# A change to a kernel

A Trainium2 kernel in raw Bass. Each change is traced through the code before it is run; then its result is given, and at the end why.

## The inputs

From the reference program:

~~~python
kernel_name = 'mk_conv_seq_d2_conv_nchw384_r2_5b8438'
~~~

The reference program's inputs, by name, type and shape:

~~~text
x: float32 [16, 192, 56, 56]
L0_conv_pw_w: float32 [192, 192]
L0_conv_pw_g: float32 [192]
L0_conv_pw_b: float32 [192]
L0_conv_pw_m: float32 [192]
L0_conv_pw_v: float32 [192]
L0_conv_dwk_w: float32 [192, 1, 13, 13]
L0_conv_dwk_g: float32 [192]
L0_conv_dwk_b: float32 [192]
L0_conv_dwk_m: float32 [192]
L0_conv_dwk_v: float32 [192]
L0_conv_dw1_w: float32 [192]
L0_conv_dw1_g: float32 [192]
L0_conv_dw1_b: float32 [192]
L0_conv_dw1_m: float32 [192]
L0_conv_dw1_v: float32 [192]
L1_conv_ln1_g: float32 [192]
L1_conv_ln1_b: float32 [192]
L1_conv_ln2_g: float32 [192]
L1_conv_ln2_b: float32 [192]
L1_conv_gamma1: float32 [192]
L1_conv_gamma2: float32 [192]
L1_conv_att_alpha: float32 [4]
L1_conv_att_w1: float32 [192, 1, 1, 1]
L1_conv_att_w3: float32 [192, 1, 3, 3]
L1_conv_att_w5: float32 [192, 1, 5, 5]
L1_conv_att_wk: float32 [192, 192]
L1_conv_att_wv: float32 [192, 192]
L1_conv_att_wr: float32 [192, 192]
L1_conv_att_wo: float32 [192, 192]
L1_conv_sp_decay: float32 [2, 192]
L1_conv_sp_first: float32 [2, 192]
L1_conv_ffn_alpha: float32 [4]
L1_conv_ffn_w1: float32 [192, 1, 1, 1]
L1_conv_ffn_w3: float32 [192, 1, 3, 3]
L1_conv_ffn_w5: float32 [192, 1, 5, 5]
L1_conv_ffn_wk: float32 [768, 192]
L1_conv_ffn_wv: float32 [192, 768]
L1_conv_ffn_wr: float32 [192, 192]
~~~

## The kernel

This version passes the check below. Parts that the changes do not touch are left out, as marked.

~~~python
from contextlib import ExitStack
import concourse.bass as bass
from concourse import mybir
F32 = mybir.dt.float32
F32R = mybir.dt.float32r
ALU = mybir.AluOpType
ACT = mybir.ActivationFunctionType
AX_X = mybir.AxisListType.X
C = 192
W = 56
HW = W * W
CT = 96
KT = C // CT
HID = 4 * C
HT = HID // 128
G = 8
NG = C // G
PJ = W // 2
K13, K5, K3 = 13, 5, 3
PITCH = 62
PXC = 2 * W
PXP = PITCH + W
JC = 4
NCH = PJ // JC
TC = JC * PXC
NQ = NCH
# ... lines 27 to 29 left out
RING = 4
QT = HW // NQ
# ... lines 32 to 40 left out
def band(k):
    dmax = (k // 2 + 1) // 2
    centre = 2 * PITCH * dmax + PXP - 1
    return dmax, centre, 2 * centre + 2, 2 * PITCH * 2 * dmax + PXP
def free(ap, pattern, offset=0):
    return bass.AP(ap.tensor, ap.offset + offset, [list(ap.ap[0])] + pattern)
def dram(t, offset, pattern):
    return bass.AP(t.tensor, offset, pattern)
def taps_view(ap, k, centre):
    return free(ap, [[PITCH, k], [1, k]], centre - (k // 2) * (PITCH + 1))
# ... lines 51 to 57 left out
class Mem:
    def __init__(self, nc, ctx):
        self.nc, self.ctx = nc, ctx
    def sb(self, name, shape, dt=F32):
        return self.ctx.enter_context(self.nc.sbuf_tensor(name, shape, dt))
    def ps(self, name, shape=(128, 512)):
        return self.ctx.enter_context(self.nc.psum_tensor(name, list(shape), F32))
    def sem(self, name):
        return self.ctx.enter_context(self.nc.semaphore(name))
def pair_batch(t, B, b, offset=None):
    row = B * G * PJ
    return dram(t, b * G * PJ if offset is None else offset, [[row, PXC], [PXC * row, NG], [1, G * PJ]])
# ... lines 70 to 72 left out
def copy_pairs(eng, to, of, signal):
    for r in range(2):
        tile, rest = slice(r * PITCH, r * PITCH + W), r * W
        part = []
        for ap in (to, of):
            dims = [list(d) for d in ap.ap]
            if dims[0][1] == PXP:
# ... lines 80 to 85 left out
def prepare(nc, ins, keep, wpw, shift_pw, f13_d, f5a_d, f5f_d, bias_d):
    with ExitStack() as ctx:
# ... lines 88 to 115 left out
        def _(sp):
            n = 0
            vecs = ins["vecs"]
            for dst, src in [
# ... lines 120 to 122 left out
                (keep.ident[:, :], ins["ident"]),
                (wpw[:, :, :], ins["pw_wt"].rearrange("(k p) n -> p k n", p=CT)),
                *[(keep.wkvr[:, :, o, :], ins["att_wt"][o].rearrange("(k p) n -> p k n", p=CT))
                  for o in range(3)],
                (keep.wo[:, :, :], ins["att_wot"].rearrange("(k p) n -> p k n", p=CT)),
# ... lines 128 to 134 left out
            ]:
                sp.dma_start(dst, src).then_inc(loads, 16)
# ... lines 137 to 139 left out
        def _(dve):
# ... lines 141 to 150 left out
            link(dve.tensor_scalar_mul(keep.decay[:, :, :], colv[:, :, V["dec0"]:V["dec0"] + 2], 1.0 / HW))
            dve.scalar_tensor_tensor(uw[:, :, :], colv[:, :, V["first0"]:V["first0"] + 2], 1.0 / HW,
                                     keep.decay[:, :, :], ALU.mult, ALU.add).then_inc(var_ready, 1)
# ... lines 154 to 160 left out
            for k in range(KT):
                link(dve.tensor_mul(wpw[:, k, :], wpw[:, k, :], sc[0:CT, 0, :]))
                own = wpw[:, k, k * CT:(k + 1) * CT]
                link(dve.tensor_add(own, own, keep.ident[0:CT, 0:CT]))
                link(dve.tensor_mul(keep.wo[:, k, :], keep.wo[:, k, :], bcv[0:CT, V["gamma1"], :]))
# ... lines 166 to 168 left out
            for k in range(KT):
                link(dve.tensor_scalar(taps_view(f13[:, k, :], K13, c13),
                                       dwk[:, k, :].rearrange("p (a b) -> p a b", a=K13),
                                       cs[:, k, 1:2], None, ALU.mult))
                mid = f13[:, k, c13:c13 + 1]
                link(dve.tensor_add(mid, mid, c1[:, k:k + 1]))
            for s in range(2):
                a = [alph[:, 4 * s + n:4 * s + n + 1] for n in range(4)]
                for k in range(KT):
                    link(dve.tensor_scalar(taps_view(f5[:, s, k, :], K5, c5),
                                           w5[:, s, k, :].rearrange("p (a b) -> p a b", a=K5),
                                           a[3], None, ALU.mult))
                    inner = taps_view(f5[:, s, k, :], K3, c5)
                    link(dve.scalar_tensor_tensor(inner, w3[:, s, k, :].rearrange("p (a b) -> p a b", a=K3),
                                                  a[2], inner, ALU.mult, ALU.add))
                    mid = f5[:, s, k, c5:c5 + 1]
                    link(dve.scalar_tensor_tensor(mid, w1[:, s, k:k + 1], a[1], mid, ALU.mult, ALU.add))
                    link(dve.tensor_add(mid, mid, a[0]))
            dve.wait_ge(expo, 1)
            link(dve.tensor_scalar_add(keep.bonus[:, :, :], keep.bonus[:, :, :], -1.0))
            folds[0] = done[0]
        @block.scalar
        def _(act):
# ... lines 192 to 195 left out
            act.activation(keep.bonus[:, :, :], uw[:, :, :], ACT.Exp).then_inc(expo, 1)
# ... lines 197 to 202 left out
def pointwise(nc, B, x, wpw, shift_pw, xpw_d):
    with ExitStack() as ctx:
# ... lines 205 to 207 left out
        NB = 7
        ps = [m.ps(f"pw_ps{i}") for i in range(NB)]
# ... lines 210 to 227 left out
        def _(pe):
            with pe.Fori(0, B // 2) as i:
                for u in range(2):
                    pe.wait_ge(loaded[u], i * 16 + 16)
                    for jp in range(PAIRS):
                        pe.wait_ge(ps_free, i * (2 * PAIRS) + (u * PAIRS + jp + 1))
                        bank = ps[jp % NB]
                        for q in range(2):
                            j = 2 * jp + q
                            for k in range(KT):
                                mm = pe.matmul(bank[0:PXC, q * C:(q + 1) * C],
                                               xin[u][:, k, j * PXC:(j + 1) * PXC], wpw[:, k, :],
                                               start=(k == 0), stop=(k == KT - 1))
                        mm.then_inc(ps_ready, 1)
        @block.vector
        def _(dve):
            dve.sem_inc(ps_free, NB)
            with dve.Fori(0, B // 2) as i:
                for u in range(2):
                    dve.wait_ge(stored[u], i * 16 + 16)
                    for jp in range(PAIRS):
                        dve.wait_ge(ps_ready, i * (2 * PAIRS) + (u * PAIRS + jp + 1))
                        dve.tensor_tensor(
                            xp[u][:, :, 2 * jp:2 * jp + 2],
                            ps[jp % NB][0:PXC, 0:2 * C].rearrange("p (q c) -> p c q", q=2),
                            free(shift_pw[0:PXC, :], [[1, C], [0, 2]]), ALU.add).then_inc(ps_free, 1)
# ... lines 254 to 265 left out
def depthwise(nc, B, name, src, parts, k, f_d, dst, post, bias_d=None, norm=None, vecs=None,
# ... lines 267 to 269 left out
    assert N <= 512
    with ExitStack() as ctx:
        m = Mem(nc, ctx)
        wt = [m.sb(f"{name}_band{u}", [PXP, G, cols]) for u in range(2)]
        raw = [m.sb(f"{name}_in{u}", [PXP, B, G, PJ]) for u in range(2)]
        z = [m.sb(f"{name}_norm{u}", [PXP, B, G, PJ]) for u in range(2)] if norm else raw
        out = [m.sb(f"{name}_out{u}", [PXP, B, G, PJ]) for u in range(2)]
        col = [m.sb(f"{name}_cols{u}", [PXP, 2, G]) for u in range(2)]
        SLOTS = 4
        wp = [[m.sb(f"{name}_band{s}_part{n}", [PXP, cols]) for n in range(2)] for s in range(SLOTS)]
        zp = [[m.sb(f"{name}_in{s}_part{n}", [PXP, PJ, B]) for n in range(2)] for s in range(SLOTS)]
# ... lines 281 to 283 left out
        ps = [m.ps(f"{name}_ps{i}") for i in range(G)]
# ... lines 285 to 294 left out
        if stats and not norm:
            sq = m.sb(f"{name}_squares", [PXP, B, G, PJ])
            part = [m.sb(f"{name}_part{n}", [PXP, B, PJ]) for n in range(2)]
# ... lines 298 to 304 left out
        step_in = PITCH if parts == PXP else W
# ... lines 306 to 308 left out
        def rest_of_band(eng, i, n):
# ... lines 310 to 312 left out
            eng.tensor_tensor(rounded(p[1]), wt[u][0:parts, cc, :], p[0], ALU.subtract).then_inc(band_split, 1)
        @block.sync
        def _(sp):
            def place(g):
                return [g * (PXC * B * G * PJ), g * G, g * (G * length)]
            def load_input(at, u):
                whole = raw[u][:, :, :, :].rearrange("p b c j -> p (b c j)")
                group = dram(src, at[0], [[B * G * PJ, PXC], [1, B * G * PJ]])
# ... lines 321 to 324 left out
                if norm:
                    sp.dma_start(col[u][:, :, :], dram(vecs, at[1] + V[norm] * C, [[0, PXP], [C, 2], [1, G]])
                                 ).then_inc(in_loaded[u], 16)
                if bias_d is not None:
                    sp.dma_start(col[u][:, 0, :], dram(bias_d, at[1], [[0, PXP], [1, G]])
                                 ).then_inc(in_loaded[u], 16)
            def load_bands(at, u):
                for r in range(2):
                    sp.dma_start(wt[u][r * step_in:r * step_in + W, :, :],
                                 dram(f_d, at[2] + PITCH * r, [[1, W], [length, G], [1, cols]])
                                 ).then_inc(w_loaded[u], 16)
            sp.wait_ge(zeroed, 4 if parts == PXP else 2)
# ... lines 337 to 339 left out
            with sp.Fori(0, NG // 2 - 1) as i:
                for u in range(2):
                    at = [sp.snap(a) for a in place(i * 2 + (u + 2))]
                    if norm:
                        through = sp.snap(i * (2 * G) + G * (u + 1))
                        sp.wait_ge(z_ready, through)
                        load_input(at, u)
                        sp.wait_ge(band_split, through)
                    else:
                        sp.wait_ge(ps_free, i * (2 * G) + G * (u + 2))
                        load_input(at, u)
                    load_bands(at, u)
        @block.tensor
        def _(pe):
            pe.sem_inc(conv_done, BASE)
            with pe.Fori(0, NG // 2) as i:
                for n in range(2 * G):
# ... lines 357 to 361 left out
                    for d in order:
                        lo, hi = max(0, -d), min(PJ, PJ - d)
                        at = 2 * PITCH * (dmax - d if flipped else dmax + d)
                        mm = split_matmul(pe, ps[cc][0:PXP, lo * B:hi * B],
                                          [x[0:parts, at:at + PXP] for x in wp[n % SLOTS]],
                                          [flat(x)[0:parts, (lo + d) * B:(hi + d) * B] for x in zp[n % SLOTS]],
                                          d == 0, d == order[-1])
                    mm.then_inc(conv_done, 1)
        @block.gpsimd
        def _(pool):
            with pool.Fori(0, NG // 2) as i:
                for n in range(2 * G):
# ... lines 374 to 378 left out
                    pool.tensor_tensor(rounded(p[1][0:parts]), by_pair(z[u][0:parts, :, cc, :]), p[0][0:parts],
                                       ALU.subtract).then_inc(in_split, 1)
        @block.vector
        def _(dve):
            for u in range(2):
                dve.memset(wt[u][:, :, :], 0.0).then_inc(zeroed, 1)
                if parts == PXP:
                    dve.memset(raw[u][:, :, :, :], 0.0).then_inc(zeroed, 1)
            if norm:
                rs, ms = stats
                wide = lambda t: free(t, [[PJ, B], [0, G // 2], [1, PJ]])
# ... lines 390 to 401 left out
                def groups(i, last):
                    for n in range(2 * G):
# ... lines 404 to 407 left out
                        dve.tensor_scalar(v, v, col[u][:, 0, cc:cc + 1], col[u][:, 1, cc:cc + 1],
                                          ALU.mult, ALU.add).then_inc(z_ready, 1)
                        rest_of_band(dve, i, n)
                        if cc >= H and (n // G == 0 or not last):
# ... lines 412 to 418 left out
            elif stats:
# ... lines 420 to 424 left out
                with dve.Fori(0, NG // 2) as i:
                    for u in range(2):
                        dve.wait_ge(ps_free, i * (2 * G) + (G * (u + 2)))
                        dve.wait_ge(summed, i * 4 + (2 * u + 2))
                        dve.tensor_reduce(part[0][:, :, :], by_pixel(out[u]), AX_X, ALU.add).then_inc(reduced, 1)
# ... lines 430 to 433 left out
                        dve.tensor_reduce(part[1][:, :, :], by_pixel(sq), AX_X, ALU.add).then_inc(reduced, 1)
# ... lines 435 to 437 left out
        def _(act):
# ... lines 439 to 441 left out
            def round_parts(i, n):
# ... lines 443 to 447 left out
                act.activation(rounded(wp[n % SLOTS][0][0:parts, :]), wt[u][0:parts, cc, :], ACT.Copy
# ... lines 449 to 451 left out
                act.activation(rounded(zp[n % SLOTS][0][0:parts]), by_pair(z[u][0:parts, :, cc, :]), ACT.Copy
                               ).then_inc(rounded_done, 1)
            def groups(i, last):
                for n in range(2 * G):
                    u, cc, _, _ = channel(i, n)
                    if n + AHEAD < 2 * G or not last:
# ... lines 458 to 464 left out
                    p = ps[cc][0:PXP, 0:N].rearrange("p (j b) -> p b j", b=B)
                    if post == "gelu":
                        act.activation(o, p, ACT.Gelu, bias=col[u][:, 0, cc:cc + 1]).then_inc(ps_free, 1)
                    else:
                        act.activation(o, p, ACT.Copy).then_inc(ps_free, 1)
                    if cc == G - 1:
                        act.wait_ge(ps_free, i * (2 * G) + (G * (u + 2)))
                        copy_pairs(act, pair_group(dst, B, i * 2 + u),
# ... lines 473 to 481 left out
def norm_scales(nc, name, s1, s2, s1_d=None, s2_d=None):
    with ExitStack() as ctx:
# ... lines 484 to 491 left out
        if s1_d is not None:
# ... lines 493 to 498 left out
        def _(dve):
            if s1_d is not None:
# ... lines 501 to 507 left out
            dve.scalar_tensor_tensor(s2[:, :], s2[:, :], 1.0 / C, t[:, :], ALU.mult, ALU.subtract
                                     ).then_inc(step, 1)
            dve.wait_ge(step, 3)
            dve.tensor_scalar(s2[:, :], s2[:, :], 0.0, LN_EPS, ALU.max, ALU.add).then_inc(var_ready, 1)
            dve.wait_ge(root, 1)
            dve.reciprocal(s2[:, :], s2[:, :]).then_inc(step, 1)
            dve.wait_ge(step, 4)
            dve.tensor_mul(s1[:, :], s1[:, :], s2[:, :]).then_inc(step, 1)
        @block.scalar
        def _(act):
            act.wait_ge(var_ready, 1)
            act.activation(s2[:, :], s2[:, :], ACT.Sqrt).then_inc(root, 1)
def transposed(bank, reverse=False):
    s = -1 if reverse else 1
    return free(bank[0:CT, :], [[PXP, JC], [s * PITCH, 2], [s, W]], PXP - 1 if reverse else 0)
def by_pixel(ap):
    return ap.rearrange("p (j r w) -> p j r w", j=JC, r=2)
def attention(nc, B, keep, mix_d, y_d, tok_d, s1_d, s2_d):
    with ExitStack() as ctx:
        m = Mem(nc, ctx)
        X = m.sb("mix_pairs", [PXP, C, PJ])
        Y = m.sb("residual_pairs", [PXC, C, PJ])
        xT = m.sb("mixT", [CT, KT, HW])
        kS = m.sb("k_all", [CT, KT, HW])
        vS = m.sb("v_all", [CT, KT, HW])
        rS = m.sb("r_all", [CT, KT, HW])
        att = m.sb("gated_wkv", [CT, KT, HW])
# ... lines 535 to 542 stand in the diff
        pads = m.sem("gaps_cleared")
        zt_ready = m.sem("mixT_in_psum")
        xT_ready = m.sem("mixT_in_sbuf")
        un_ready = m.sem("projection_in_psum")
        un_read = m.sem("projection_evacuated")
        kt_done = m.sem("k_by_column_done")
        sr_done = m.sem("receptance_ready")
        g_done = m.sem("wkv_gated")
        out_ps_ready = m.sem("attention_out_in_psum")
        tok_done = m.sem("tok_done")
# ... lines 553 to 563 stand in the diff
        e_arg = m.sem("input_exponent_done")
        a_exp = m.sem("decay_factor_ready")
        e_exp = m.sem("input_factor_ready")
        ev_done = m.sem("input_times_v_done")
        p_done = m.sem("numerator_scan_done")
        q_done = m.sem("denominator_scan_done")
        n_done = m.sem("numerator_done")
        d_done = m.sem("denominator_done")
        ln_done = m.sem("denominator_logged")
        rec_done = m.sem("denominator_inverted")
        wkv_done = m.sem("wkv_divided")
        block = ctx.enter_context(nc.Block())
        UC = 3
        UT = UC * NCH
        ZT = KT * NCH
        class Tile:
            def __init__(self, i, m_):
                self.i, self.m, self.ct = i, m_, m_ % 2
            def at(self, per, offset=0):
                return self.i * (2 * per) + (self.m * per + offset)
            def image(self, per, offset=0):
                return self.i * per + (self.m // 2 * per + offset)
        class Image:
            def __init__(self, i):
                self.i = i
            def at(self, per, offset):
                return self.i * per + offset
        def need(eng, sem, value):
            if not isinstance(value, int) or value > 0:
                eng.wait_ge(sem, value)
        def at_superstep(i, m_, of):
            return isinstance(i, int) and (i, m_) == of
        FIRST, SECOND, LAST = (0, 0), (0, 1), (B - 1, 2)
        columns_at = [p for p in range(UNITS) if p not in ROWS_AT]
        class Unit:
            def __init__(self, i, m_, rows, q, position):
                self.i, self.m, self.rows, self.q, self.position = i, m_, rows, q, position
                self.tile = Tile(i, m_ if rows else m_ - 1)
                self.ct, self.way = self.tile.ct, 0 if rows else 1
# ... lines 603 to 608 stand in the diff
            if at_superstep(i, m_, FIRST):
                return [Unit(i, m_, True, q, NQ + q) for q in range(NQ)]
            if at_superstep(i, m_, LAST):
                return [Unit(i, m_, False, q, q) for q in range(NQ)]
            return [Unit(i, m_, True, ROWS_AT.index(p), p) if p in ROWS_AT
                    else Unit(i, m_, False, columns_at.index(p), p) for p in range(UNITS)]
        def stepped(i, m_):
            now = units_of(i, m_)
            old = [None] if at_superstep(i, m_, FIRST) else units_of(i, m_ - 1)[-1:]
            new = [None, None] if at_superstep(i, m_, LAST) else units_of(i, m_ + 1)[:2]
            line = old + now + new
            return [(line[n + 1], line[n], line[n + 2], line[n + 3]) for n in range(len(now))]
        def former(unit):
            if at_superstep(unit.i, unit.m, FIRST) or at_superstep(unit.i, unit.m, LAST):
                back = 1
            else:
                back = unit.position - (ROWS_AT if unit.rows else columns_at)[unit.q - 1]
            return (unit.slot - back) % RING, unit.count(back)
        def supersteps(eng, step):
            step(0, 0)
            step(0, 1)
            with eng.Fori(0, B - 1) as i:
                step(i, 2)
                step(i, 3, done=Image(i))
            step(B - 1, 2)
        def part_of(t, unit):
            if unit.rows:
                return t[:, unit.ct, unit.q * QT:(unit.q + 1) * QT].rearrange("p (a b) -> p a b", b=W)
            by_column = t[:, unit.ct, :].rearrange("p (r w) -> p w r", r=W)
            return by_column[:, unit.q * QW:(unit.q + 1) * QW, :]
        def grid(t):
            return t[:, 0:QT].rearrange("p (a b) -> p a b", b=W)
        @block.sync
        def _(sp):
            def load_x(b):
                copy_pairs(sp, by_group(X), pair_batch(mix_d, B, b), x_loaded)
            def load_y(b, offset=None):
                sp.dma_start(by_group(Y), pair_batch(y_d, B, b, offset)).then_inc(y_loaded, 16)
            def store(b, squares, stores):
                sp.wait_ge(sq_done, squares)
                sp.dma_start(pair_batch(tok_d, B, b), by_group(Y)).then_inc(stored, 16)
                for d, t in ((s1_d, s1), (s2_d, s2)):
                    sp.dma_start(dram(d, b * PJ, [[B * PJ, PXC], [1, PJ]]), t[:, :]).then_inc(stored, 16)
                sp.wait_ge(stored, stores)
            sp.wait_ge(pads, 1)
            load_x(0)
            load_y(0)
            sp.wait_ge(zt_ready, ZT)
            load_x(1)
            with sp.Fori(0, B - 2) as i:
                sp.wait_ge(zt_ready, i * ZT + 2 * ZT)
                load_x(i + 2)
                next_y = sp.snap((i + 1) * (G * PJ))
                marks = [sp.snap(i * n + a) for n, a in ((PJ, PJ + 1), (48, 48))]
                store(i, *marks)
                load_y(i + 1, next_y)
# ... lines 665 to 687 stand in the diff
                if group == 0:
                    pe.wait_ge(g_done, image.at(2, 3))
                for jp in (2 * group, 2 * group + 1):
                    pe.wait_ge(tok_done, image.at(PJ, 2 * jp + 1))
                    for q in range(2):
                        j = 2 * jp + q
                        for ct in range(KT):
                            mm = pe.matmul(o_ps[jp % 2][0:PXC, q * C:(q + 1) * C],
                                           att[:, ct, PXC * j:PXC * (j + 1)],
                                           keep.wo[:, ct, :], start=(ct == 0), stop=(ct == KT - 1))
                    mm.then_inc(out_ps_ready, 1)
            def step(i, m_, done=None):
                if not any(unit.rows for unit in units_of(i, m_)):
                    return
                r = Tile(i, m_)
                if r.ct == 0:
                    pe.wait_ge(x_loaded, r.image(32, 32))
                    turn(r, 0)
                for t in range(NCH):
                    if t + 1 < NCH and r.ct == 0:
                        turn(r, t + 1)
                    project(r, t)
                    if t > 1 and done is not None:
                        project_out(done, t - 2)
                if done is not None:
                    project_out(done, NCH - 2)
                    project_out(done, NCH - 1)
            supersteps(pe, step)
            for group in range(NCH):
                project_out(Image(B - 1), group)
        @block.scalar
        def _(act):
            act.sem_inc(xT_ready, KT)
            act.sem_inc(un_read, UC)
            act.sem_inc(sq_done, 1)
            for sem in (a_exp, e_exp, ln_done, rec_done):
                act.sem_inc(sem, NQ)
            def mix(r, t):
                if r.ct or t >= NCH:
                    return
                need(act, un_ready, r.at(UT, UC * (t + 1) - UT))
# ... lines 729 to 741 stand in the diff
                act.activation(rS[:, r.ct, :], rS[:, r.ct, :], ACT.Sigmoid).then_inc(sr_done, 1)
                act.preload_act_table_set("natural_log_exp_and_others")
            def factors(unit):
# ... lines 745 to 751 stand in the diff
                act.wait_ge(d_done, unit.count())
                act.activation(e, e, ACT.Ln).then_inc(ln_done, 1)
                act.wait_ge(ln_done, unit.count())
                act.activation(e, e, ACT.Exp, scale=-1.0).then_inc(rec_done, 1)
            def column_k(unit):
                if unit is None or unit.rows:
                    return
                if unit.q == 0:
                    act.wait_ge(un_read, unit.tile.at(UT, UT + UC))
                act.wait_ge(wkv_done, unit.count(RING))
                act.activation(grid(E[unit.slot]), part_of(kS, unit), ACT.Copy).then_inc(kt_done, 1)
            def squares(image, group):
                for j in range(JC * group, JC * (group + 1)):
                    act.wait_ge(tok_done, image.at(PJ, j + 4))
                    act.wait_ge(sq_done, image.at(PJ, j + 1))
                    act.activation(junk[:, :], Y[:, :, j], ACT.Square, accum_out=s2[:, j:j + 1]
                                   ).then_inc(sq_done, 1)
            def step(i, m_, done=None):
                steps = stepped(i, m_)
                rows = any(unit.rows for unit in units_of(i, m_))
                r = Tile(i, m_)
                if rows:
                    mix(r, 0)
                if steps[0][1] is None:
                    mix(r, 1)
                    for t in range(NCH):
                        evacuate(r, t)
                        mix(r, t + 2)
                    factors(steps[0][0])
                for unit, before, after, second in steps:
                    column_k(second)
                    if after is not None:
                        factors(after)
                    if rows and steps[0][1] is not None and unit.position + 2 in ROWS_AT:
                        t = ROWS_AT.index(unit.position + 2)
                        evacuate(r, t)
                        mix(r, t + 2)
                    invert(unit)
                    if rows and steps[0][1] is not None and unit.position == 0:
                        mix(r, 1)
                    if rows and unit.position == UNITS - 3:
                        receptance(r)
                    if done is not None and unit.position - 1 in RESIDUAL_AT:
                        squares(done, RESIDUAL_AT.index(unit.position - 1))
                if done is not None:
                    squares(done, NCH - 1)
            supersteps(act, step)
            for group in range(NCH):
# ... lines 800 to 806 stand in the diff
                pool.wait_ge(o_done, unit.count())
# ... lines 808 to 813 stand in the diff
                pool.wait_ge(wkv_done, unit.count(
                    1 if at_superstep(unit.i, unit.m, SECOND) and unit.position == 0 else 2))
                pool.wait_ge(e_exp, unit.count())
                pool.tensor_tensor(grid(EV[unit.slot % 2]), grid(E[unit.slot]), part_of(vS, unit), ALU.mult
                                   ).then_inc(ev_done, 1)
            def divide(unit):
                pool.wait_ge(n_done, unit.count())
                pool.wait_ge(rec_done, unit.count())
                pool.tensor_tensor(part_of(vS, unit), grid(EV[unit.slot % 2]), grid(E[unit.slot]), ALU.mult
                                   ).then_inc(wkv_done, 1)
            def step(i, m_, done=None):
                steps = stepped(i, m_)
                if steps[0][1] is None:
                    exponents(steps[0][0])
                for unit, before, after, _ in steps:
                    at_once = at_superstep(i, m_, SECOND) and unit.position == 0
                    if at_once:
                        divide(before)
                    weigh(unit)
                    if after is not None:
                        exponents(after)
                    if before is not None and not at_once:
                        divide(before)
                if after is None:
                    divide(unit)
            supersteps(pool, step)
        @block.vector
        def _(dve):
# ... lines 842 to 849 stand in the diff
                    k = kS[:, unit.ct, unit.q * QT:(unit.q + 1) * QT]
                else:
                    dve.wait_ge(kt_done, unit.tile.at(NQ, unit.q + 1))
                    k = E[unit.slot][:, :]
                o = O[unit.slot]
                if unit.q == 0:
                    dve.memset(o[:, 0:1], NEG).then_inc(carry_done, 1)
                    start = NEG
                else:
                    slot, count = former(unit)
# ... lines 860 to 894 stand in the diff
                                              else 2 * UNITS))
                dve.tensor_tensor(att[:, tile.ct, :], vS[:, tile.ct, :], rS[:, tile.ct, :], ALU.mult
                                  ).then_inc(g_done, 1)
            def add_residual(image, group):
                if group == 0:
                    dve.wait_ge(y_loaded, image.at(16, 16))
                for j in range(JC * group, JC * (group + 1)):
                    q = j % 2
                    if q == 0:
                        dve.wait_ge(out_ps_ready, image.at(PJ // 2, j // 2 + 1))
                    dve.scalar_tensor_tensor(Y[:, :, j], o_ps[(j // 2) % 2][0:PXC, q * C:(q + 1) * C], 1.0,
                                             Y[:, :, j], ALU.mult, ALU.add, accum_out=s1[:, j:j + 1]
                                             ).then_inc(tok_done, 1)
            def step(i, m_, done=None):
                steps = stepped(i, m_)
# ... lines 910 to 916 stand in the diff
                    sums(unit)
                    outputs(unit)
                    if second is not None:
# ... lines 920 to 927 stand in the diff
                add_residual(Image(B - 1), group)
def feed_forward(nc, B, ins, keep, mix_d, tok_d, out):
    with ExitStack() as ctx:
        m = Mem(nc, ctx)
        X = [m.sb(f"ffn_mix{u}", [PXP, C, PJ]) for u in range(2)]
        T = [m.sb(f"ffn_tok{u}", [PXP, C, PJ]) for u in range(2)]
        wk = m.sb("ffn_wk", [CT, KT, HID])
        wv = m.sb("ffn_wv", [128, HT, C])
        wr = m.sb("ffn_wr", [CT, KT, C])
        gam = m.sb("gamma2", [128, C])
        wk_parts = [m.sb(f"ffn_wk_part{n}", [CT, KT, HID]) for n in range(2)]
        wv_parts = [m.sb(f"ffn_wv_part{n}", [128, HT, C]) for n in range(2)]
        wr_parts = [m.sb(f"ffn_wr_part{n}", [CT, KT, C]) for n in range(2)]
        xT = [[m.sb(f"ffn_mixT{u}_part{n}", [CT, KT, TC]) for n in range(2)] for u in range(2)]
        kk = [[m.sb(f"hidden{u}_part{n}", [128, HT, TC]) for n in range(2)] for u in range(2)]
        KW = 3
        whole = [m.sb(f"hidden_whole{u}", [128, TC]) for u in range(KW)]
        sg = [m.sb(f"ffn_gate{u}", [CT, KT, TC]) for u in range(2)]
        gv = m.sb("gated", [CT, KT, TC])
        res = [m.sb(f"result{u}", [CT, KT, TC]) for u in range(2)]
        z_ps = [m.ps(f"f_mixT_ps{i}") for i in range(KT)]
        t_ps = [m.ps(f"f_tokT_ps{i}") for i in range(KT)]
        h_ps = [m.ps(f"f_hid_ps{i}") for i in range(2)]
        v_ps = [m.ps(f"f_out_ps{i}") for i in range(KT)]
# ... lines 952 to 974 left out
        CH = 2 * NCH
        @block.tensor
        def _(pe):
# ... lines 978 to 981 left out
            def turn(i, n, src, banks, free_sem, ready):
                u, t = n // NCH % 2, n % NCH
                for ct in range(KT):
                    pe.wait_ge(free_sem, i * (CH * KT) + (KT * n + ct + 1))
                    for jj in range(JC):
                        tr = pe.transpose(banks[ct][0:CT, jj * PXP:(jj + 1) * PXP],
                                          src[u][:, ct * CT:(ct + 1) * CT, JC * t + jj], keep.ident[:, :])
                    tr.then_inc(ready, 1)
            def images(i, last):
                for n in range(CH):
                    pe.wait_ge(xl_ready, i * (CH * KT) + (KT * n + 2 * KT))
                    for a in range(KT + HT):
# ... lines 994 to 1006 left out
                        for k in range(KT):
                            mm = split_matmul(pe, h_ps[a % 2][0:M, 0:TC], [x[:, k, part] for x in w],
                                              [x[:, k, :] for x in xT[n % 2]], k == 0, k == KT - 1)
                        mm.then_inc(r_ready if a < KT else h_ready, 1)
                    if n + 1 < CH or not last:
                        if (n + 1) % NCH == 0:
                            pe.wait_ge(x_loaded[(n + 1) // NCH % 2], i * 32 + (32 if n + 1 < CH else 64))
                        turn(i, n + 1, X, z_ps, xl_ready, zt_ready)
                    if n % NCH == 0:
                        pe.wait_ge(t_loaded[n // NCH], i * 32 + 32)
                    turn(i, n, T, t_ps, res_done, tt_ready)
                    for h in range(HT):
                        pe.wait_ge(kl_ready, i * (CH * HT) + (HT * n + h + 1 + KW))
                        for ct in range(KT):
                            if h == 0:
                                pe.wait_ge(gv_done, i * (CH * KT) + (KT * n + ct + 1))
                            mm = split_matmul(pe, v_ps[ct][0:CT, 0:TC],
                                              [x[:, h, ct * CT:(ct + 1) * CT] for x in wv_parts],
                                              [x[:, h, :] for x in kk[n % 2]], h == 0, h == HT - 1)
                            if h == HT - 1:
                                mm.then_inc(v_ready, 1)
            pe.wait_ge(x_loaded[0], 32)
            turn(0, 0, X, z_ps, xl_ready, zt_ready)
# ... lines 1030 to 1033 left out
        def _(act):
            act.wait_ge(w_loaded, 64)
            for w, parts in ((wk, wk_parts), (wr, wr_parts), (wv, wv_parts)):
                if w is wv:
                    act.wait_ge(w_folded, HT)
                act.activation(rounded(parts[0][:, :, :]), w[:, :, :], ACT.Copy).then_inc(w_high, 1)
            def mix(i, n):
                act.wait_ge(h_ready, i * (CH * HT) + HT * (n + 1))
                for ct in range(KT):
                    act.wait_ge(zt_ready, i * (CH * KT) + (KT * n + ct + 1))
                    act.activation(rounded(by_pixel(xT[n % 2][0][:, ct, :])),
                                   transposed(z_ps[ct], reverse=True), ACT.Copy).then_inc(xh_ready, 1)
            def high_of_hidden(i, n, h):
                act.wait_ge(kk_ready, i * (CH * HT) + (HT * n + h + 1))
                act.activation(rounded(kk[n % 2][0][:, h, :]), whole[h % KW][:, :], ACT.Copy
                               ).then_inc(kh_ready, 1)
            def images(i, last):
                for n in range(CH):
                    for ct in range(KT):
                        act.wait_ge(gv_done, i * (CH * KT) + (KT * n + 1))
                        act.wait_ge(r_ready, i * (CH * KT) + (KT * n + ct + 1))
                        act.activation(sg[n % 2][:, ct, :], h_ps[ct][0:CT, 0:TC], ACT.Sigmoid
# ... lines 1056 to 1061 left out
                    if n + 1 < CH or not last:
# ... lines 1063 to 1068 left out
        def _(pool):
            for t in (*X, *T):
                pool.memset(t[:, :, :], 0.0).then_inc(gaps, 1)
            for n, (w, parts) in enumerate(((wk, wk_parts), (wr, wr_parts), (wv, wv_parts))):
                pool.wait_ge(w_high, n + 1)
                pool.tensor_tensor(rounded(parts[1][:, :, :]), w[:, :, :], parts[0][:, :, :], ALU.subtract
                                   ).then_inc(w_split, 1)
            pool.sem_inc(kl_ready, KW)
            def images(i, last):
                for n in range(CH):
                    for h in range(HT):
                        pool.wait_ge(kh_ready, i * (CH * HT) + (HT * n + h + 1))
                        pool.tensor_tensor(rounded(kk[n % 2][1][:, h, :]), whole[h % KW][:, :],
                                           kk[n % 2][0][:, h, :], ALU.subtract).then_inc(kl_ready, 1)
# ... lines 1083 to 1086 left out
        def _(dve):
# ... lines 1088 to 1096 left out
            def rest_of_mix(i, n):
                for ct in range(KT):
                    dve.wait_ge(xh_ready, i * (CH * KT) + (KT * n + ct + 1))
                    dve.tensor_tensor(rounded(by_pixel(xT[n % 2][1][:, ct, :])), transposed(z_ps[ct], reverse=True),
                                      by_pixel(xT[n % 2][0][:, ct, :]), ALU.subtract).then_inc(xl_ready, 1)
            def images(i, last):
                for n in range(CH):
                    for h in range(HT):
                        dve.wait_ge(kl_ready, i * (CH * HT) + (HT * n + h + 1))
                        dve.wait_ge(h_ready, i * (CH * HT) + (HT * (n + 2) + h + 1))
                        bank = h_ps[h % 2][:, 0:TC]
                        dve.tensor_scalar_max(whole[h % KW][:, :], bank, 0.0).then_inc(relu_done, 1)
                    if n + 1 < CH or not last:
                        rest_of_mix(i, n + 1)
                    for ct in range(KT):
                        dve.wait_ge(v_ready, i * (CH * KT) + (KT * (n + 2) + ct + 1))
                        dve.wait_ge(g_ready, i * (CH * KT) + (KT * n + ct + 1))
                        dve.tensor_mul(gv[:, ct, :], v_ps[ct][0:CT, 0:TC], sg[n % 2][:, ct, :]
                                       ).then_inc(gv_done, 1)
                    for ct in range(KT):
                        if ct == 0:
                            dve.wait_ge(stored[n % 2], i * (16 * NCH) + 16 * (n // 2 + 1))
                        dve.wait_ge(gv_done, i * (CH * KT) + (KT * (n + 1) + ct + 1))
                        dve.wait_ge(tt_ready, i * (CH * KT) + (KT * n + ct + 1))
                        dve.tensor_tensor(by_pixel(res[n % 2][:, ct, :]), by_pixel(gv[:, ct, :]),
                                          transposed(t_ps[ct]), ALU.add).then_inc(res_done, 1)
# ... lines 1123 to 1127 left out
        def _(sp):
            for dst, src in [(wk, ins["ffn_wkt"].rearrange("(k p) n -> p k n", p=CT)),
                             (wv, ins["ffn_wvt"].rearrange("(k p) n -> p k n", p=128)),
                             (wr, ins["ffn_wrt"].rearrange("(k p) n -> p k n", p=CT))]:
                sp.dma_start(dst[:, :, :], src).then_inc(w_loaded, 16)
# ... lines 1133 to 1136 left out
            def images(i, reload):
                for n in range(CH):
                    u, t = n // NCH, n % NCH
                    at = i * (2 * C * HW) + (u * C * HW + t * TC)
                    if reload:
                        at = sp.snap(at)
                    sp.wait_ge(res_done, i * (CH * KT) + (KT * (n + 2)))
                    sp.dma_start(dram(out, at, [[HW, CT], [CT * HW, KT], [1, TC]]), res[n % 2][:, :, :]
                                 ).then_inc(stored[n % 2], 16)
                    if t == NCH - 1 and reload:
# ... lines 1147 to 1153 left out
            for u in range(2):
                sp.wait_ge(stored[u], 16 * (NCH * (B // 2) + 1))
class Kept:
    def __init__(self, m):
        self.ident = m.sb("identity", [PXP, PXP])
        self.wkvr = m.sb("kvr_weights", [CT, KT, 3, C])
        self.wo = m.sb("attention_out_weights", [CT, KT, C])
        self.decay = m.sb("wkv_decay", [CT, KT, 2])
        self.bonus = m.sb("wkv_bonus", [CT, KT, 2])
def build(nc, B, ins, out, debug=None):
# ... lines 1164 to 1176 left out
    with ExitStack() as ctx:
        m = Mem(nc, ctx)
        keep = Kept(m)
        with ExitStack() as inner:
            mi = Mem(nc, inner)
            wpw, shift_pw = mi.sb("pointwise_weights", [CT, KT, C]), mi.sb("pointwise_shift", [128, C])
            prepare(nc, ins, keep, wpw, shift_pw, f13_d, f5a_d, f5f_d, bias_d)
            pointwise(nc, B, ins["x"], wpw, shift_pw, xpw_d)
        with ExitStack() as inner:
            mi = Mem(nc, inner)
            s1, s2 = mi.sb("y_sum", [PXP, B * PJ]), mi.sb("y_square_sum", [PXP, B * PJ])
# ... lines 1188 to 1190 left out
            depthwise(nc, B, "omni1", y_d, PXP, K5, f5a_d, mixa_d, "copy", norm="ln1_g",
                      vecs=ins["vecs"], stats=(s2, s1))
        attention(nc, B, keep, mixa_d, y_d, tok_d, s1_d, s2_d)
        with ExitStack() as inner:
            mi = Mem(nc, inner)
            s1, s2 = mi.sb("t_sum", [PXP, B * PJ]), mi.sb("t_square_sum", [PXP, B * PJ])
            norm_scales(nc, "ln2", s1, s2, s1_d, s2_d)
            depthwise(nc, B, "omni2", tok_d, PXP, K5, f5f_d, mixf_d, "copy", norm="ln2_g",
                      vecs=ins["vecs"], stats=(s2, s1))
        feed_forward(nc, B, ins, keep, mixf_d, tok_d, out)
def layout(inputs):
# ... lines 1202 to 1215 left out
    return {
# ... lines 1217 to 1220 left out
        "ident": np.eye(PXP, dtype=np.float32),
# ... lines 1222 to 1240 left out
~~~

## The check

Each version is built for the chip and then run in the instruction-level simulator with its race detector on. The run must end, and the outputs must be finite and agree with the reference within bounds. A version can fail by a data race, a semaphore race, a deadlock, NaN or inf, wrong values, a read of memory that it has not written, or a refusal by the build. The simulator fills memory that was never written with NaN and refuses most reads of bytes that still belong to an earlier tile.

## Change 1, to the kernel above

~~~diff
--- before.py
+++ after.py
@@ -535,8 +535,7 @@
         s1 = m.sb("tok_sum", [PXC, PJ])
         s2 = m.sb("tok_square_sum", [PXC, PJ])
         junk = m.sb("tok_squares", [PXC, C])
-        z_ps = [m.ps(f"mixT_ps{i}") for i in range(KT)]
-        u_ps = [m.ps(f"proj_ps{i}") for i in range(3)]
+        zu_ps = [m.ps(f"proj_ps{i}") for i in range(2)]
         o_ps = [m.ps(f"out_ps{i}") for i in range(2)]
         x_loaded = m.sem("mix_loaded")
         y_loaded = m.sem("residual_loaded")
@@ -553,11 +552,16 @@
         sq_done = m.sem("tok_squared")
         stored = m.sem("tok_stored")
         O = [m.sb(f"run_max{u}", [CT, 1 + QT]) for u in range(RING)]
-        A = [m.sb(f"decay_factor{u}", [CT, QT]) for u in range(2)]
+        AX = [m.sb(f"decay_exponent{u}", [CT, QT]) for u in range(2)]
+        A = [m.ps(f"decay_factor{u}") for u in range(2)]
         E = [m.sb(f"input_factor{u}", [CT, QT]) for u in range(RING)]
         EV = [m.sb(f"input_times_v{u}", [CT, QT]) for u in range(2)]
-        P = [m.sb(f"numerator_state{u}", [CT, QT]) for u in range(RING)]
-        Q = [m.sb(f"denominator_state{u}", [CT, QT]) for u in range(RING)]
+        PQ = m.ps("sums_state", (128, 2, 512))
+        Q, P = PQ[0:CT, 0, 0:QT], PQ[0:CT, 1, 0:QT]
+        decay_ps = PQ[0:CT, 0, QT:QT + 2 * KT]
+        last = [m.sb(f"sums_last{u}", [CT, 2]) for u in range(RING)]
+        kept = m.sem("sums_last_kept")
+        decay_kept = m.sem("decay_in_psum")
         carry_done = m.sem("run_max_carried")
         o_done = m.sem("run_max_done")
         a_arg = m.sem("decay_exponent_done")
@@ -603,6 +607,8 @@
                 self.slot = (UNITS * (m_ % 2) + position) % RING
                 self.bonus = keep.bonus[:, self.ct, self.way:self.way + 1]
                 self.decay = keep.decay[:, self.ct, self.way:self.way + 1]
+                at = 2 * self.ct + self.way
+                self.decay_ps = decay_ps[:, at:at + 1]
             def count(self, before=0):
                 return self.i * (2 * UNITS) + (self.m * UNITS + self.position + 1 - before)
         def units_of(i, m_):
@@ -665,23 +671,47 @@
             store(B - 2, (B - 1) * PJ + 1, (B - 1) * 48)
             load_y(B - 1)
             store(B - 1, B * PJ + 1, B * 48)
+        def turned_bank(t, ct):
+            return zu_ps[(turned_at(t) + ct) % 2]
+        def turned_at(t):
+            return KT * t if t < 2 else (KT + UC) * t - UC
+        def projected_bank(ct, t, o):
+            return zu_ps[(projected_at(t) + o if ct == 0 else PER_IMAGE + UC * t + o) % 2]
+        def projected_at(t):
+            return turned_at(t + 1) + KT if t + 1 < NCH else turned_at(t) + KT + UC
+        PER_IMAGE = (KT + UC) * NCH
+        assert (PER_IMAGE + UC * NCH) % 2 == 0
         @block.tensor
         def _(pe):
             pe.wait_ge(pads, 1)
+            def bank_free(r, t, ct):
+                if t < 2:
+                    if KT * t + ct >= 2:
+                        pe.wait_ge(xT_ready, r.image(ZT, KT * t + ct - 2 + 1 + KT))
+                    else:
+                        pe.wait_ge(un_read, r.at(UT, UC + ct - 1))
+                else:
+                    pe.wait_ge(un_read, r.at(UT, UC * (t - 2) + ct + 2 + UC))
+            def projected_bank_free(r, t, o):
+                turned = r.ct == 0 and t + 1 < NCH
+                if turned and o < 2:
+                    pe.wait_ge(xT_ready, r.image(ZT, KT * (t + 1) + o + 1 + KT))
+                else:
+                    pe.wait_ge(un_read, r.at(UT, UC * t + o - 2 + 1 + UC))
             def turn(r, t):
                 for ct in range(KT):
-                    pe.wait_ge(xT_ready, r.image(ZT, KT * t + ct + 1))
+                    bank_free(r, t, ct)
                     for jj in range(JC):
-                        tr = pe.transpose(z_ps[ct][0:CT, jj * PXP:(jj + 1) * PXP],
+                        tr = pe.transpose(turned_bank(t, ct)[0:CT, jj * PXP:(jj + 1) * PXP],
                                           X[:, ct * CT:(ct + 1) * CT, JC * t + jj], keep.ident[:, :])
                     tr.then_inc(zt_ready, 1)
             def project(r, t):
                 if r.ct == 0:
                     pe.wait_ge(xT_ready, r.image(ZT, KT * (t + 1) + KT))
                 for o in range(UC):
-                    pe.wait_ge(un_read, r.at(UT, UC * t + o + 1))
+                    projected_bank_free(r, t, o)
                     for k in range(KT):
-                        mm = pe.matmul(u_ps[o][0:CT, 0:TC], keep.wkvr[:, k, o, r.ct * CT:(r.ct + 1) * CT],
+                        mm = pe.matmul(projected_bank(r.ct, t, o)[0:CT, 0:TC], keep.wkvr[:, k, o, r.ct * CT:(r.ct + 1) * CT],
                                        xT[:, k, t * TC:(t + 1) * TC], start=(k == 0), stop=(k == KT - 1))
                     mm.then_inc(un_ready, 1)
             def project_out(image, group):
@@ -729,13 +759,14 @@
                 for ct in range(KT):
                     act.wait_ge(zt_ready, r.image(ZT, KT * t + ct + 1))
                     act.activation(xT[:, ct, t * TC:(t + 1) * TC].rearrange("p (j r w) -> p j r w", j=JC, r=2),
-                                   transposed(z_ps[ct], reverse=True), ACT.Copy).then_inc(xT_ready, 1)
+                                   transposed(turned_bank(t, ct), reverse=True), ACT.Copy).then_inc(xT_ready, 1)
             def evacuate(r, t):
                 if t == 0:
                     need(act, g_done, r.at(1))
                 for o, dst in enumerate((kS, vS, rS)):
                     act.wait_ge(un_ready, r.at(UT, UC * t + o + 1))
-                    act.activation(dst[:, r.ct, TC * t:TC * (t + 1)], u_ps[o][0:CT, 0:TC], ACT.Copy
+                    act.activation(dst[:, r.ct, TC * t:TC * (t + 1)], projected_bank(r.ct, t, o)[0:CT, 0:TC],
+                                   ACT.Copy
                                    ).then_inc(un_read, 1)
             def receptance(r):
                 act.wait_ge(un_read, r.at(UT, UT + UC))
@@ -745,7 +776,8 @@
                 act.wait_ge(e_arg, unit.count())
                 act.activation(E[unit.slot][:, :], E[unit.slot][:, :], ACT.Exp).then_inc(e_exp, 1)
                 act.wait_ge(a_arg, unit.count())
-                act.activation(A[unit.slot % 2][:, :], A[unit.slot % 2][:, :], ACT.Exp, bias=unit.decay
+                act.wait_ge(p_done, unit.count(2))
+                act.activation(A[unit.slot % 2][0:CT, 0:QT], AX[unit.slot % 2][:, :], ACT.Exp, bias=unit.decay
                                ).then_inc(a_exp, 1)
             def invert(unit):
                 e = E[unit.slot][:, :]
@@ -800,7 +832,7 @@
                 squares(Image(B - 1), group)
         @block.gpsimd
         def _(pool):
-            for sem in (wkv_done, e_arg, ev_done):
+            for sem in (wkv_done, e_arg, a_arg, ev_done):
                 pool.sem_inc(sem, NQ)
             def exponents(unit):
                 pool.wait_ge(wkv_done, unit.count(RING))
@@ -808,6 +840,10 @@
                 o, e = O[unit.slot], E[unit.slot]
                 k = kS[:, unit.ct, unit.q * QT:(unit.q + 1) * QT] if unit.rows else e[:, :]
                 pool.tensor_tensor(e[:, :], k, o[:, 1:1 + QT], ALU.subtract).then_inc(e_arg, 1)
+                pool.wait_ge(carry_done, unit.count())
+                pool.wait_ge(a_exp, unit.count(2))
+                pool.tensor_tensor(AX[unit.slot % 2][:, :], o[:, 0:QT], o[:, 1:1 + QT], ALU.subtract
+                                   ).then_inc(a_arg, 1)
             def weigh(unit):
                 if unit.rows:
                     pool.wait_ge(un_read, unit.tile.at(UT, UC * unit.q + UC + 2))
@@ -842,8 +878,10 @@
             dve.memset(X[:, :, :], 0.0).then_inc(pads, 1)
             dve.sem_inc(tok_done, 3)
             dve.sem_inc(g_done, 1)
-            for sem in (carry_done, o_done, a_arg, p_done, q_done, n_done, d_done):
+            for sem in (carry_done, o_done, p_done, q_done, n_done, d_done, kept):
                 dve.sem_inc(sem, NQ)
+            dve.tensor_copy(decay_ps, keep.decay[:, :, :].rearrange("p k n -> p (k n)")).then_inc(decay_kept, 1)
+            dve.wait_ge(decay_kept, 1)
             def run_max(unit):
                 if unit.rows:
                     dve.wait_ge(un_read, unit.tile.at(UT, UC * unit.q + UC + 1))
@@ -860,35 +898,30 @@
                     dve.wait_ge(o_done, count)
                     start = O[slot][:, QT:QT + 1]
                     dve.tensor_copy(o[:, 0:1], start).then_inc(carry_done, 1)
-                dve.tensor_tensor_scan(o[:, 1:1 + QT], free(unit.decay, [[0, QT]]), k, start,
+                dve.tensor_tensor_scan(o[:, 1:1 + QT], free(unit.decay_ps, [[0, QT]]), k, start,
                                        ALU.add, ALU.max).then_inc(o_done, 1)
-            def decay_exponent(unit):
-                o = O[unit.slot]
-                dve.wait_ge(carry_done, unit.count())
-                dve.wait_ge(o_done, unit.count())
-                dve.tensor_tensor(A[unit.slot % 2][:, :], o[:, 0:QT], o[:, 1:1 + QT], ALU.subtract
-                                  ).then_inc(a_arg, 1)
-            def scan(unit, state, factor, added):
-                start = state[former(unit)[0]][:, QT - 1:QT] if unit.q else 0.0
-                return dve.tensor_tensor_scan(state[unit.slot][:, :], factor[:, :], added[:, :], start,
+            def scan(unit, n, state, added):
+                start = last[former(unit)[0]][:, n:n + 1] if unit.q else 0.0
+                return dve.tensor_tensor_scan(state, A[unit.slot % 2][0:CT, 0:QT], added[:, :], start,
                                               ALU.mult, ALU.add)
             def sums(unit):
-                a = A[unit.slot % 2]
                 dve.wait_ge(e_exp, unit.count())
                 dve.wait_ge(a_exp, unit.count())
-                dve.wait_ge(d_done, unit.count(RING))
-                scan(unit, Q, a, E[unit.slot]).then_inc(q_done, 1)
+                dve.wait_ge(kept, unit.count(1))
+                dve.wait_ge(d_done, unit.count(1))
+                scan(unit, 0, Q, E[unit.slot]).then_inc(q_done, 1)
                 dve.wait_ge(ev_done, unit.count())
-                dve.wait_ge(n_done, unit.count(RING))
-                scan(unit, P, a, EV[unit.slot % 2]).then_inc(p_done, 1)
+                dve.wait_ge(n_done, unit.count(1))
+                scan(unit, 1, P, EV[unit.slot % 2]).then_inc(p_done, 1)
             def outputs(unit):
                 e, ev = E[unit.slot][:, :], EV[unit.slot % 2][:, :]
                 dve.wait_ge(q_done, unit.count())
-                dve.scalar_tensor_tensor(e, e, unit.bonus, Q[unit.slot][:, :], ALU.mult, ALU.add
+                dve.scalar_tensor_tensor(e, e, unit.bonus, Q, ALU.mult, ALU.add
                                          ).then_inc(d_done, 1)
                 dve.wait_ge(p_done, unit.count())
-                dve.scalar_tensor_tensor(ev, ev, unit.bonus, P[unit.slot][:, :], ALU.mult, ALU.add
+                dve.scalar_tensor_tensor(ev, ev, unit.bonus, P, ALU.mult, ALU.add
                                          ).then_inc(n_done, 1)
+                dve.tensor_copy(last[unit.slot][:, :], PQ[0:CT, :, QT - 1]).then_inc(kept, 1)
             def gate(tile):
                 dve.wait_ge(sr_done, tile.at(1, 1))
                 dve.wait_ge(wkv_done, tile.at(UNITS, UNITS + NQ if at_superstep(tile.i, tile.m + 1, LAST)
@@ -910,7 +943,6 @@
                 if steps[0][1] is None:
                     for n in range(2):
                         run_max(steps[n][0])
-                        decay_exponent(steps[n][0])
                 for unit, before, after, second in steps:
                     if unit.position == 1 and m_ > 1:
                         gate(Tile(i, m_ - 2))
@@ -920,8 +952,6 @@
                         run_max(second)
                     if done is not None and unit.position in RESIDUAL_AT:
                         add_residual(done, RESIDUAL_AT.index(unit.position))
-                    if second is not None:
-                        decay_exponent(second)
             supersteps(dve, step)
             gate(Tile(B - 1, 1))
             for group in range(NCH):
~~~

### Trace

1. The hunks in order.
 - `z_ps` (2 banks) and `u_ps` (3 banks) become `zu_ps` (2 banks).
 - `A` moves from SBUF to two PSUM banks. `AX` (SBUF, 2) takes the exponents. Four-deep `P` and `Q` become one tensor `PQ` (128,2,512). `decay_ps` sits in its first half, `last` is a ring of 4, and `kept` and `decay_kept` are new.
 - `Unit.decay_ps` picks one of four columns.
 - PE gets bank formulas and the waits `bank_free` and `projected_bank_free`.
 - ACT reads `turned_bank` and `projected_bank`, and `factors` gains a `p_done` wait.
 - Pool computes `AX` and owns the `a_arg` credit.
 - DVE credits `kept`, fills `decay_ps`, loses `decay_exponent`, and scans in PSUM.

2. Space. PSUM per partition: 2+2+2 banks plus 4 KiB for `PQ` gives 8 banks, exactly the 16 KiB. `keep` holds SBUF only. TC = QT = 448, so `Q` is columns 0:448 of the first bank, `decay_ps` 448:452, and `P` 0:448 of the second. SBUF shrinks.

3. Bank numbering, ct 0. PE issues turn0 (uses 0,1), turn1 (2,3), project0 (4-6), turn2 (7,8), project1 (9-11), and so on to turn6 (27,28), project5 (29-31), project6 (32-34). `turned_at` gives 0, 2, 7, ..., 27; `projected_at` gives 4, 9, ..., 29, 32. `PER_IMAGE` = 35; ct 1 takes 35..55, 56 in all, so parity survives to the next image. Each use must wait for ACT's read of the use two before it.

4. `bank_free` values. `xT_ready` starts at 2, `un_read` at 3, UT is 21.
 - Turn1 ct 0 (use 2) needs use 0 read: 2+1 = 3; the formula gives 2-2+1+2 = 3.
 - Turn2 ct 0 (use 7) needs use 5, project0 o=1: 3+2 = 5; the formula gives 0+0+2+3 = 5. With ct 1 it is 6, matching use 6.
 - Turn0 of a later image (m=2) needs use 54, the second-last projection: 3+42-1 = 44; the formula gives 42+3+0-1 = 44. For ct 1 it is 45. On the first image, 2 and 3 pass at once.

5. `projected_bank_free` values.
 - Project0 o=0 needs turn1 ct 0: 2+3 = 5; the formula gives 2+0+1+2 = 5.
 - o=2 needs its own o=0: 4; the formula gives 0+0+1+3 = 4.
 - Project6 of ct 0, o=0 (use 32) needs project5 o=1: 3+17 = 20; the formula gives 18-2+1+3 = 20.
 - Ct 1, t=0, o=0 (use 35) needs project6 o=1 of ct 0: 3+20 = 23; the formula gives 21+2 = 23.
 Every reuse of a bank is ordered behind its reader, so PE and ACT never meet in one.

6. Does sharing two banks let PE and ACT block each other? In the first superstep ACT reads mix0, mix1, evacuate0, mix2, evacuate1, mix3, exactly PE's write order. Later supersteps call `mix(r, 1)` after position 0 and `evacuate(r, t)` at `ROWS_AT[t] - 2`. The order is the same provided `ROWS_AT[0]` exceeds 2. That line is left out, but the passing code's two turn banks already needed it.

7. In m_=3, `project(r,t)` o=2 now waits for `evacuate(r,t)` o=0, and `project_out(done,t-2)` stands behind it. DVE can stop in `add_residual` at position R with group g. ACT still advances through evacuation at position R+1, since `factors` for R+2 needs only `run_max` of R+2 and `p_done` of R, both earlier on DVE. Freedom from a cycle therefore needs `ROWS_AT[g+2] <= RESIDUAL_AT[g] + 3`, where the old code needed it for g+1. Both tables are left out, so this remains a risk and not a finding.

8. `A` reuse. ACT's exponential for unit u waits `p_done` at `unit.count(2)`. The first unit has count 8, so it waits for 6 under a credit of 7; the third waits for 8, the first unit's scan. Is the Q scan that reads the same bank also finished? Before `factors(u+1)`, ACT ran `invert(u-1)`, whose `d_done` wait follows DVE's `q_done` wait for u-1. This covers it. DVE reads `A` only after `a_exp`.

9. `AX` and `O`. Pool waits `o_done` and `carry_done` for the unit and `a_exp` at count(2), so both inputs are written and ACT has read the old `AX`. ACT waits `a_arg`, now credited 7 by Pool. The removed DVE function took its waits with it. Does `run_max(second)`, unit u+2, overwrite `O` of u-2 under Pool's read? DVE has just waited `a_exp` for u, which follows `a_arg` for u and hence Pool's earlier read, itself waited through `a_exp` of u-2. Ordered.

10. One copy of `PQ`. `sums(u)` waits `kept`, `d_done` and `n_done` at count(1), so all three readers of u-1 have completed before Q and P are overwritten. `last[u]` is written after `q_done` and `p_done` waits. The next scan reads `last[former]` after `kept.count(1)`. A former unit lies less than four units back wherever the old ring of 4 states worked, so the slot still holds it. At q=0 the start is 0.0. Column order agrees: n=0 is Q, n=1 is P in both `last` and `PQ[0:CT, :, QT - 1]`.

11. Slots across supersteps: m=0 position 13 gives 1, m=1 position 0 gives 14 % 4 = 2, m=1 position 13 gives 3, m=2 position 0 gives 0. The parity for `A`, `AX` and `EV` alternates throughout.

12. Operands. The Trainium skill's page on PSUM allows a VectorE instruction one tensor input from PSUM and reads a second as zeros. The state scan has `A` in PSUM with E or EV in SBUF; the run-max scan has `decay_ps` in PSUM and k in SBUF; each output op has Q or P only. Writes are fp32. Pool's operands `AX`, `O`, `E` are SBUF, as GpSimd requires. ACT's bias remains the SBUF `unit.decay`.

13. `decay_ps`. The copy flattens (k n), so column 2*ct+way equals `keep.decay[:, ct, way]`. It is waited through `decay_kept`, and no scan reaches column 448. Only DVE touches the `PQ` banks, so no collision arises there.

14. Deadlock among the factor waits. Pool at step u waits for `a_exp` of u-1, issued by ACT at step u-2. ACT at step u waits for `p_done` of u-1, which needs `weigh(u-1)` from Pool's step u-1. Each of these two dependencies points to an earlier step, with no cycle among them.

15. Weighing. No race, illegal operand or wrong index was found. The riskiest new access is PE's write into a shared `zu_ps` bank, closed by `projected_bank_free` and `bank_free`, whose counts match use n-2 everywhere sampled. The remaining doubt is step 7, a deadlock resting on unseen tables. The forecast is a pass.

Verdict before the run: it passes the check (chance of passing: 83 in 100).

### Result

The version passed the check. It also gave the right result on a Trainium2 chip.

## Why change 1 passed

A near version failed with a data race:

~~~text
RaceCondition: Single-core race (core 0)
WRITE(sums_state) without proper synchronization with prior op READ(sums_state) which is DVE instruction #933, but this WRITE is only synchronized with DVE instructions through #931.
Prior Instruction I-5569 : DVE TensorCopy out=[dt.float32@sums_last1_set:[[2, 96], [1, 2]]] in=[dt.float32@sums_state_set+447:[[1024, 96], [512, 2]]]  update:S[sums_last_kept]++1
[cut]
~~~

From that version to this one:

~~~diff
--- before.py
+++ after.py
@@ -908,6 +908,5 @@
                 dve.wait_ge(e_exp, unit.count())
                 dve.wait_ge(a_exp, unit.count())
-                if unit.q:
-                    dve.wait_ge(kept, former(unit)[1])
+                dve.wait_ge(kept, unit.count(1))
                 dve.wait_ge(d_done, unit.count(1))
                 scan(unit, 0, Q, E[unit.slot]).then_inc(q_done, 1)
~~~

The place most easily broken is the single `PQ`, which replaces four `Q` and four `P` buffers. Every unit overwrites it while the previous unit has three readers: the two `scalar_tensor_tensor` ops and the `tensor_copy` into `last`. `dve.wait_ge(kept, unit.count(1))` orders the copy, and the `d_done` and `n_done` waits at `count(1)` order the other two.

The near version had `if unit.q:` and `former(unit)[1]`. That skipped the wait at q = 0, and otherwise waited for the preceding one of the `NQ` = 7 pieces of the same scan, which may lie several units back when rows and columns interleave. Its message names a WRITE of `sums_state` against DVE #933, the copy from column 447 into `sums_last1`, with synchronization only through #931. In the code the copy comes two instructions after the `d_done` op, so #931 is likely that op. The `n_done` wait stands only before the P scan, so the write is likely the Q scan. The message does not say which of the two gaps was hit.

The deciding rule, from the message and the code, is that program order on DVE does not order a later write behind an earlier read; a wait or an explicit drain must. For data passed between consecutive Vector instructions without a wait, the Trainium skill's Vector page reports only read-after-write hazards. This version passed in the simulator and gave the right result on a chip; the near version on a chip: not run.

The trace in hindsight. The forecast was right. Step 10 decided it: `kept`, `d_done` and `n_done` at `unit.count(1)` cover all three readers of the previous unit. The first unit has count 8, so its wait for 7 is met by the credit `NQ` = 7.

The bank counts of steps 3 to 5 recount correctly, including 44 for turn 0 of the second image and 23 for the first projection of ct 1. One clause of step 7 is false: the old code did not need the same bound for g+1. There `decay_exponent(second)` stood after `add_residual`, so `factors` for R+2 would block ACT at position R+1, and the old bound was `ROWS_AT[g+1] <= RESIDUAL_AT[g] + 2`. The forecast does not rest on it.

Steps 6 and 7 rested on the left-out `ROWS_AT` and `RESIDUAL_AT`. The passing runs settle that these tables cause no deadlock. Step 10 also leaned on the old four-deep ring for the distance in `former`, and its doubt about `last` is closed by the same result.

To carry over. When a ring of state buffers becomes one buffer, check that each overwrite waits for every reader of the immediately preceding unit, a small copy of the last column included, and not only for the unit whose carry it needs.
